# A change to a kernel

A Trainium2 kernel in raw Bass. Each change is traced through the code before it is run; then its result is given, and at the end why.

## The inputs

From the reference program:

~~~python
kernel_name = 'mk_gnn_preln_d4_gnn_r16_9e0f8b'
~~~

The reference program's inputs, by name, type and shape:

~~~text
x: float32 [6250, 96]
src: int32 [100000]
dst: int32 [100000]
L0_gnn_qW: float32 [96, 96]
L0_gnn_kW: float32 [96, 96]
L0_gnn_vW: float32 [96, 96]
L1_gnn_W: float32 [96, 96]
L1_gnn_b: float32 [96]
L3_gnn_W1: float32 [96, 96]
L3_gnn_b1: float32 [96]
L3_gnn_W2: float32 [96, 96]
L3_gnn_b2: float32 [96]
~~~

## The kernel

This version passes the check below. Parts that the changes do not touch are left out, as marked.

~~~python
from contextlib import ExitStack, contextmanager
import concourse.bass as bass
from concourse import mybir
ALU = mybir.AluOpType
ACT = mybir.ActivationFunctionType
AX = mybir.AxisListType
F32, F16, BF16, F8 = mybir.dt.float32, mybir.dt.float16, mybir.dt.bfloat16, mybir.dt.float8e4
I32, U8 = mybir.dt.int32, mybir.dt.uint8
P = 128
NODES, EDGES, D, HEADS = 6250, 100000, 96, 4
DH = D // HEADS
TILES = -(-NODES // P)
LAST = NODES - (TILES - 1) * P
GROUP = 2 * P
GROUPS = -(-NODES // GROUP)
WIDE = GROUPS * GROUP
PAIRS = (TILES + 1) // 2
BTILES = 2 * PAIRS
RUN = 36
CAP = P * RUN
SCAN = 125
CHUNK = 5
CHUNKS = GROUPS // CHUNK
AV = D + HEADS + 1
RING = 7
BODIES = TILES // RING
PANEL = TILES * P
LO = 2048.0
SCALE = 64.0
EXACT = 16.0
EPS_LN, EPS_ATT, EPS_MSG = 1e-5, 1e-8, 1e-7
STEPS, ALPHA, BETA = 10, 0.1, 0.9
THETA = BETA ** STEPS + ALPHA * sum(BETA ** i for i in range(STEPS))
class Sig:
    def __init__(self, ctx, nc, name):
        self.sem = ctx.enter_context(nc.semaphore(name))
        self.count = 0
        self.frames = []
    def now(self, more=0):
        value = self.count + more
        for i, per in self.frames:
            if per:
                value = i * per + value
        return self, value
    def by(self, ins, n=1):
        ins.then_inc(self.sem, n)
        self.count += n
        return self.now()
def wait(eng, *tokens):
    for sig, value in tokens:
        if not isinstance(value, int) or value > 0:
            eng.wait_ge(sig.sem, value)
def settle(eng, spare):
    eng.sem_inc(spare.sem, 1)
class Net:
    def __init__(self, nc, ctx):
        self.nc = nc
        self.v, self.a, self.pe, self.pool, self.sp = nc.vector, nc.scalar, nc.tensor, nc.gpsimd, nc.sync
        self.sigs = []
        def sig(name):
            self.sigs.append((name, Sig(ctx, nc, name)))
            return self.sigs[-1][1]
        self.sv, self.sa, self.se, self.sg = sig("sv"), sig("sa"), sig("se"), sig("sg")
        self.ld = sig("ld")
        self.kv = [sig("kv0"), sig("kv1")]
        self.row = sig("row")
        self.stored = sig("stored")
        self.spare = Sig(ctx, nc, "spare")
        self.used = sig("used")
        self.free = sig("free")
        self.done = sig("done")
        self.ring = [sig(f"ring{r}") for r in range(RING)]
        for s, start in ((self.se, 1), (self.stored, 1), (self.used, RING - 1), (self.free, RING),
                         (self.done, RING)):
            self.pe.sem_inc(s.sem, start)
            s.count = start
    def buf(self, ctx, name, shape, dt):
        return ctx.enter_context(self.nc.sbuf_tensor(name, shape, dt))
    def bank(self, ctx, name, dt=F32):
        return ctx.enter_context(self.nc.psum_tensor(name, [P, 2048 // mybir.dt.size(dt)], dt))
    def V(self, ins):
        return self.sv.by(ins)
    def A(self, ins):
        return self.sa.by(ins)
    def E(self, ins):
        return self.se.by(ins)
    def G(self, ins):
        return self.sg.by(ins)
    def meet(self, *engines):
        own = [(self.v, self.sv), (self.a, self.sa), (self.pe, self.se), (self.pool, self.sg)]
        for e in engines:
            for _, s in own:
                wait(e, s.now())
    @contextmanager
    def loop(self, trips, **per):
        start = {n: s.count for n, s in self.sigs}
        with self.nc.Fori(0, trips) as i:
            for n, s in self.sigs:
                s.frames.append((i, per.get(n, 0)))
            yield i
        found = {n: s.count - start[n] for n, s in self.sigs if s.count != start[n]}
        if found != per:
            raise ValueError(f"increments in one pass: {found}")
        for n, s in self.sigs:
            s.frames.pop()
            s.count = start[n] + trips * per.get(n, 0)
def over(ap, n):
    return ap.unsqueeze(2).to_broadcast([ap.shape[0], ap.shape[1], n])
def under(ap, n):
    return ap.unsqueeze(1).to_broadcast([ap.shape[0], n, ap.shape[1]])
def layernorm_relu(n, s):
    v, a = n.v, n.a
    m, var, rstd = s.col
    n.meet(v, a)
    t = n.V(v.tensor_reduce(m[:], s.X[:], AX.X, ALU.add))
    wait(v, t)
    t = n.V(v.tensor_scalar(m[:], m[:], 1.0 / D, None, ALU.mult))
    wait(v, t)
    t = n.V(v.tensor_tensor(s.H[:], s.X[:], over(m[:], D), ALU.subtract))
    wait(a, t)
    t = n.A(a.square(s.T, s.H[:]))
    wait(v, t)
    t = n.V(v.tensor_reduce(var[:], s.T, AX.X, ALU.add))
    wait(v, t)
    t = n.V(v.tensor_scalar(var[:], var[:], 1.0 / D, EPS_LN, ALU.mult, ALU.add))
    t = inv_sqrt(n, rstd, var, t)
    wait(v, t)
    return n.V(v.scalar_tensor_tensor(s.H[:], s.H[:], 0.0, over(rstd[:], D), ALU.max, ALU.mult))
def inv_sqrt(n, y, x, t):
    wait(n.a, t)
    t = n.A(n.a.sqrt(y[:], x[:]))
    wait(n.v, t)
    return n.V(n.v.reciprocal(y[:], y[:]))
def linear(n, s, name, src, w, cols, bias, finish, **per):
    a, pe, nc = n.a, n.pe, n.nc
    rows_in = D + 1 if bias else D
    n.meet(n.v, a, pe, n.pool)
    with ExitStack() as ctx:
        tr = [n.bank(ctx, f"{name}_tr{i}") for i in range(2)]
        mm = [n.bank(ctx, f"{name}_mm{i}") for i in range(4)]
        with n.loop(BODIES, **per) as i:
            n.meet(n.v, a, pe)
            t = n.A(a.activation(s.stage[:], src[:, bass.ts(i, RING), :], ACT.Copy))
            wait(pe, t)
            moved = []
            for j in range(RING):
                t = n.E(pe.transpose(tr[j // 4][0:D, (j % 4) * P:(j % 4 + 1) * P], s.stage[:, j, :], s.ident[:]))
                if j in (3, RING - 1):
                    wait(a, t)
                    moved.append(n.A(a.activation(s.aT[0:D, (j // 4) * 4 * P:(j + 1) * P],
                                                  tr[j // 4][0:D, 0:(j % 4 + 1) * P], ACT.Copy)))
            ends = []
            for j in range(RING):
                if j in (0, 4):
                    wait(pe, moved[j // 4])
                if j >= 4:
                    wait(pe, ends[j - 4])
                o = mm[j % 4][:, 0:cols]
                t = n.E(pe.matmul(o, s.aT[0:rows_in, j * P:(j + 1) * P], w[0:rows_in, 0:cols], start=True, stop=True))
                ends.append(finish(i, j, o, t))
    n.meet(n.v, a, pe, n.pool)
def bucket_edges(n, s, src_in, dst_in):
    v, a, pe, pool, sp, nc = n.v, n.a, n.pe, n.pool, n.sp, n.nc
    with ExitStack() as ctx:
        dall = n.buf(ctx, "dall", [SCAN, EDGES // SCAN], I32)
        below = n.buf(ctx, "below", [SCAN, GROUPS], F32)
        junk = n.buf(ctx, "junk", [SCAN, EDGES // SCAN], BF16)
        first_f = n.buf(ctx, "first_f", [1, GROUPS], F32)
        first = n.buf(ctx, "first", [1, GROUPS], I32)
        es = n.buf(ctx, "es", [P, GROUPS, RUN], I32)
        ed = n.buf(ctx, "ed", [P, GROUPS, RUN], I32)
        ti = n.buf(ctx, "ti", [P, GROUPS, RUN], I32)
        base = n.buf(ctx, "base", [P, GROUPS], F32)
        valid = n.buf(ctx, "valid", [P, GROUPS, RUN], F32)
        tile1 = n.buf(ctx, "tile1", [P, GROUPS, RUN], F32)
        sloc = n.buf(ctx, "sloc", [P, GROUPS, RUN], F32)
        dloc = n.buf(ctx, "dloc", [P, GROUPS, RUN], F32)
        keep = n.buf(ctx, "keep", [P, TILES, RUN], BF16)
        bt = n.buf(ctx, "bt", [P, TILES, RUN], BF16)
        seen = n.buf(ctx, "seen", [P, TILES, RUN], BF16)
# ... lines 181 to 183 left out
        vals = n.buf(ctx, "vals", [P, RUN, 2, TILES], BF16)
        pc = n.bank(ctx, "pc")
        pp = n.bank(ctx, "pp")
        po = n.bank(ctx, "po")
        sp.dma_start(dall[:], dst_in.rearrange("(p e) -> p e", p=SCAN)).then_inc(n.ld.sem, 16)
        n.ld.count += 16
        wait(v, n.ld.now())
        for g in range(GROUPS):
            t = n.V(v.tensor_scalar(junk[:], dall[:], float(g * GROUP), None, ALU.is_lt, ALU.add,
# ... lines 193 to 201 left out
        for g in range(GROUPS):
            at = sp.value_load(first[0:1, g:g + 1], min_val=0, max_val=EDGES - CAP)
            for buf_, arr in ((es, src_in), (ed, dst_in)):
                sp.dma_start(buf_[:, g, :], arr[bass.ds(at, CAP)].rearrange("(p r) -> p r", p=P)).then_inc(n.ld.sem, 16)
        n.ld.count += 32 * GROUPS
        t = n.G(pool.iota(base[:], [[GROUP, GROUPS]], base=0, channel_multiplier=0,
# ... lines 208 to 211 left out
        n.V(v.memset(keep[:, :, 0:1], 0.0))
        wait(v, n.ld.now())
        t = n.V(v.tensor_tensor(dloc[:], ed[:], over(base[:], RUN), ALU.subtract))
        wait(v, t)
# ... lines 216 to 229 left out
        with n.loop(GROUPS, sv=5 + RUN, sg=2, se=1 + RUN, sa=1) as g:
# ... lines 231 to 270 left out
def attention_and_adjacency(n, s):
    v, a, pe, pool, sp = n.v, n.a, n.pe, n.pool, n.sp
    with ExitStack() as ctx:
        ix = [n.buf(ctx, f"ix{i}", [P, GROUPS], I32) for i in range(2)]
        sd = [n.buf(ctx, f"sd{i}", [P, 2, GROUPS], F32) for i in range(2)]
        q3 = [n.buf(ctx, f"q3_{i}", [P, 3, D], BF16) for i in range(2)]
        kv = [n.buf(ctx, f"kv_{i}", [P, GROUPS, 2 * D], F32) for i in range(2)]
        row = [n.buf(ctx, f"row_{i}", [P, WIDE], F8) for i in range(2)]
        col = [n.buf(ctx, f"col_{i}", [P, 2 * GROUPS, P], F8) for i in range(2)]
# ... lines 280 to 284 left out
        sc = [n.buf(ctx, f"sc{i}", [P, CHUNK * HEADS], F32) for i in range(2)]
        wv = [n.buf(ctx, f"wv{i}", [P, CHUNK, AV], F32) for i in range(2)]
        rden = n.buf(ctx, "rden", [P, HEADS], F32)
        most = n.buf(ctx, "most", [P, 2 * (GROUPS // 2 + 1)], F32)
# ... lines 289 to 299 left out
        PER = dict(sv=178, sa=58, se=220, sg=2, kv0=16 * GROUPS, kv1=16 * GROUPS, row=64, stored=1)
        with n.loop(PAIRS, **PER) as i:
            n.meet(v, a, pe)
            t_kvread = [None, None]
            end_row, end_col, q_in, sd_in = [None, None], [None, None], [None, None], [None, None]
            wait(v, n.stored.now())
            wait(a, n.stored.now())
            kv_here = [n.kv[b].now(16 * GROUPS) for b in range(2)]
            for b in range(2):
# ... lines 309 to 315 left out
            for c in range(n_ch + 3):
# ... lines 317 to 413 left out
                if 2 <= c <= n_ch + 1:
# ... lines 415 to 430 left out
                    if e % CHUNKS == CHUNKS - 1:
                        wait(v, summed[e], n.sv.now())
                        t = n.V(v.tensor_scalar(rden[:], pr[:, D:D + HEADS], EPS_ATT, None, ALU.add))
                        wait(v, t)
# ... lines 435 to 438 left out
                        pr_read = n.V(v.tensor_copy(s.odeg[:, bass.ds(2 * i + b, 1)], pr[:, AV - 1:AV]))
            wait(v, n.sv.now())
            t = n.V(v.tensor_reduce(rden[:, 0:1], most[:], AX.X, ALU.max))
            wait(v, t)
            n.V(v.tensor_tensor(s.most[:], s.most[:], rden[:, 0:1], ALU.max))
            for b in range(2):
# ... lines 445 to 448 left out
                n.row.by(sp.dma_start(s.t_d[2 * i + b, :, :], col[b][:].bitcast(U8).rearrange("p m e -> p (m e)")), 16)
            wait(sp, n.row.now())
            sp.sem_inc(n.stored.sem, 1)
            n.stored.count += 1
            for b in range(2):
                sig, value = t_kvread[b]
                wait(pool, (sig, value - PER["sv"]))
                t = n.G(pool.tensor_copy(ix[b][:], s.idx[:, 2 * i + b, :]))
                wait(pool, t)
# ... lines 458 to 462 left out
        for e in (v, a, pe, pool, sp):
            wait(e, n.row.now())
def aggregate(n, s, ps, panels, U, cols, finish):
    pe, sp = n.pe, n.sp
    mat = s.t_d if panels else s.c_d
    if not panels:
        wait(sp, n.done.now())
    def body(i):
        used0, free0, done0 = n.used.now(), n.free.now(), n.done.now()
        for r in range(RING):
            if panels or r == RING - 1:
                wait(sp, (n.done, done0[1] + (r + 1) - RING))
            else:
                wait(sp, (n.used, used0[1] + (r + 1) - (RING - 1)))
            settle(sp, n.spare)
            slot = s.ring[:, r, :]
            if panels:
                src = mat[RING * i + r, :, 0:PANEL]
                n.ring[r].by(sp.dma_start(slot, src), 16)
            else:
                src = mat[r * RING:(r + 1) * RING, :, bass.ds(i * (RING * P), RING * P)].rearrange("t p e -> p t e")
                n.ring[r].by(sp.dma_start(slot.rearrange("p (t e) -> p t e", t=RING), src), 16)
        w8 = s.ring[:].bitcast(F8)
        if panels:
            for r in range(RING):
                wait(pe, n.ring[r].now(), (n.free, free0[1] + (r + 1) - RING))
                settle(pe, n.spare)
                w = w8[:, r, :].rearrange("p (k e) -> p k e", e=P)
                for k in range(TILES):
                    t = pe.matmul(ps[r][:, 0:cols], w[:, k, :], U[:, k, 0:cols], start=k == 0, stop=k == TILES - 1)
                t = n.done.by(t)
                finish(i, r, ps[r], t)
        else:
            ends = []
            for r in range(RING):
                wait(pe, n.ring[r].now())
                settle(pe, n.spare)
                w = w8[:, r, :].rearrange("p (t j e) -> p t j e", t=RING, j=RING)
                for q in range(RING):
                    for j in range(RING):
                        if r == 0 and q == 0:
                            wait(pe, (n.free, free0[1] + (j + 1) - RING))
                            settle(pe, n.spare)
                        t = pe.matmul(ps[j][:, 0:cols], w[:, q, j, :], U[:, r * RING + q, 0:cols],
                                      start=r == q == 0, stop=r == q == RING - 1)
                        if r == q == RING - 1:
                            ends.append(n.done.by(t))
                if r < RING - 1:
                    n.used.by(t)
            for j in range(RING):
                finish(i, j, ps[j], ends[j])
    return body
def split16(n, src, U, at, t):
    v, a = n.v, n.a
    hi = U[:, :, at:at + D]
    wait(a, t)
    t = n.A(a.activation(hi, src, ACT.Copy))
    wait(v, t)
    t = n.V(v.tensor_tensor(src, src, hi, ALU.subtract))
    wait(a, t)
    return n.A(a.activation(U[:, :, at + D:at + 2 * D], src, ACT.Copy, scale=LO))
def softmax_layer(n, s, ps):
    v, a = n.v, n.a
    t_h = layernorm_relu(n, s)
    with ExitStack() as ctx:
        cols = 4 * D + 1
        U = n.buf(ctx, "u1", [P, TILES, cols], F16)
        lo = [n.buf(ctx, f"lo1_{j}", [P, 2, D], F32) for j in range(RING)]
        dn = [n.buf(ctx, f"dn1_{j}", [P, 2, D], F32) for j in range(RING)]
        e = [n.buf(ctx, f"e1_{j}", [P, D], F32) for j in range(RING)]
        Y = n.buf(ctx, "y1", [P, TILES, D], F32)
        n.V(v.memset(U[:, :, cols - 1:cols], 1.0))
        wait(a, t_h)
        t = n.A(a.activation(s.T, s.H[:], ACT.Exp))
        wait(v, t)
        t = n.V(v.scalar_tensor_tensor(Y[:], s.H[:], 0.25, s.T, ALU.mult, ALU.mult))
        split16(n, s.T, U, 0, t)
        split16(n, Y[:], U, 2 * D, t)
        def finish(i, j, p_, t):
            tile = bass.ds(RING * i + j, 1)
            sums = p_[:, 0:4 * D].rearrange("p (w h d) -> p w h d", w=2, h=2)
            wait(a, t)
            t = n.A(a.activation(lo[j][:], sums[:, :, 1, :], ACT.Copy, scale=1.0 / LO))
            wait(v, t)
            t = n.V(v.tensor_tensor(dn[j][:], lo[j][:], sums[:, :, 0, :], ALU.add))
            n.free.by(v.tensor_copy(s.ideg[:, tile], p_[:, cols - 1:cols]))
            wait(v, t)
            n.V(v.tensor_scalar(e[j][:], dn[j][:, 0, :], 0.5, EPS_MSG, ALU.is_gt, ALU.mult))
            t = n.V(v.tensor_scalar(lo[j][:, 0, :], dn[j][:, 0, :], 0.5, None, ALU.max))
            wait(v, t)
            t = n.V(v.reciprocal(lo[j][:, 0, :], lo[j][:, 0, :]))
            wait(v, t)
            t = n.V(v.scalar_tensor_tensor(dn[j][:, 1, :], dn[j][:, 1, :], 4.0, lo[j][:, 0, :], ALU.mult, ALU.mult))
            wait(v, t)
            t = n.V(v.tensor_tensor(dn[j][:, 1, :], dn[j][:, 1, :], e[j][:], ALU.add))
            wait(v, t)
            n.V(v.tensor_tensor(s.T[:, tile, :], dn[j][:, 1, :].unsqueeze(1), s.H[:, tile, :], ALU.add))
        n.meet(v, a, n.pe)
        body = aggregate(n, s, ps, False, U, cols, finish)
        with n.loop(BODIES, used=RING - 1, free=RING, done=RING, sv=7 * RING, sa=RING,
                    **{f"ring{r}": 16 for r in range(RING)}) as i:
            n.meet(v, a)
            body(i)
        n.meet(v, a, n.pe, n.pool)
def appnp_layer(n, s, ps):
    v, a, pe = n.v, n.a, n.pe
    t_h = layernorm_relu(n, s)
    rs, rc, g = s.col
    wait(v, t_h)
    t = n.V(v.tensor_scalar(rs[:], s.odeg[:, 0:TILES], 1.0, None, ALU.max))
    t = n.V(v.tensor_scalar(rc[:], s.ideg[:], 1.0, None, ALU.max))
    inv_sqrt(n, rs, rs, t)
    t = inv_sqrt(n, rc, rc, t)
    with ExitStack() as ctx:
        Ua = n.buf(ctx, "u2a", [P, TILES, 2 * D], F16)
        Ub = n.buf(ctx, "u2b", [P, TILES, 2 * D], F16)
        UF = n.buf(ctx, "u2f", [P, TILES, D], F32)
        lo = [n.buf(ctx, f"lo2_{j}", [P, D], F32) for j in range(RING)]
        z = [n.buf(ctx, f"z2_{j}", [P, D], F32) for j in range(RING)]
        uf = [n.buf(ctx, f"uf2_{j}", [P, D], F32) for j in range(RING)]
        res = [n.buf(ctx, f"r2_{j}", [P, D], F32) for j in range(RING)]
        wait(v, t)
        t = n.V(v.scalar_tensor_tensor(g[:], rs[:], BETA, rc[:], ALU.mult, ALU.mult))
        t = n.V(v.scalar_tensor_tensor(s.T, s.H[:], SCALE, over(rc[:], D), ALU.mult, ALU.mult))
        wait(v, t)
        t = n.V(v.tensor_scalar(s.H[:], s.T, ALPHA, None, ALU.mult))
        split16(n, s.T, Ua, 0, t)
        def finish_into(Un):
            def finish(i, j, p_, t):
                tile = bass.ds(RING * i + j, 1)
                wait(a, t)
                t = n.A(a.activation(lo[j][:], p_[:, D:2 * D], ACT.Copy, scale=1.0 / LO))
                wait(v, t)
                t = n.free.by(v.tensor_tensor(z[j][:], lo[j][:], p_[:, 0:D], ALU.add))
                wait(v, t)
                t = n.V(v.scalar_tensor_tensor(uf[j][:], z[j][:], g[:, tile], s.H[:, tile, :].rearrange("p a d -> p (a d)"),
                                               ALU.mult, ALU.add))
                wait(a, t)
                n.A(a.activation(UF[:, tile, :], uf[j][:].unsqueeze(1), ACT.Copy))
                hi = Un[:, tile, 0:D].rearrange("p a d -> p (a d)")
                t = n.A(a.activation(hi, uf[j][:], ACT.Copy))
                wait(v, t)
                t = n.V(v.tensor_tensor(res[j][:], uf[j][:], hi, ALU.subtract))
                wait(a, t)
                n.A(a.activation(Un[:, tile, D:2 * D].rearrange("p a d -> p (a d)"), res[j][:], ACT.Copy, scale=LO))
            return finish
        per = dict(free=RING, done=RING, sv=2 * RING, sa=4 * RING,
                   **{f"ring{r}": 16 for r in range(RING)})
        with n.loop(STEPS // 2, **{k: 2 * BODIES * c for k, c in per.items()}):
            for U, Un in ((Ua, Ub), (Ub, Ua)):
                n.meet(pe)
                settle(pe, n.spare)
                body = aggregate(n, s, ps, True, U, 2 * D, finish_into(Un))
                with n.loop(BODIES, **per) as i:
                    n.meet(v, a)
                    body(i)
        n.meet(v, a, pe, n.pool)
        t = n.V(v.reciprocal(rc[:], rc[:]))
        wait(v, t)
        t = n.V(v.scalar_tensor_tensor(s.T, UF[:], 1.0 / (SCALE * THETA), over(rc[:], D), ALU.mult, ALU.mult))
        wait(v, t)
        n.V(v.tensor_tensor(s.X[:], s.X[:], s.T, ALU.add))
        n.meet(v, a, pe, n.pool)
def gcn_layer(n, s, ps):
    v, a, pe = n.v, n.a, n.pe
    t_h = layernorm_relu(n, s)
    deg, dinv, g = s.col
    wait(v, t_h)
    t = n.V(v.tensor_scalar(deg[:], s.ideg[:], 1.0, None, ALU.add))
    t = inv_sqrt(n, dinv, deg, t)
    wait(v, t)
    ring_per = dict(used=RING - 1, free=RING, done=RING, **{f"ring{r}": 16 for r in range(RING)})
    with ExitStack() as ctx:
        U = n.buf(ctx, "u3", [P, TILES, 3 * D], F16)
        UD = n.buf(ctx, "ud3", [P, TILES, D], F32)
        lo = [n.buf(ctx, f"lo3_{j}", [P, D], F32) for j in range(RING)]
        z = [n.buf(ctx, f"z3_{j}", [P, D], F32) for j in range(RING)]
        n.V(v.tensor_scalar(g[:], dinv[:], 1.0 / SCALE, None, ALU.mult))
        t = n.V(v.scalar_tensor_tensor(UD[:], s.H[:], SCALE, over(dinv[:], D), ALU.mult, ALU.mult))
        wait(v, t)
        t = n.V(v.tensor_copy(s.T, UD[:]))
        split16(n, s.T, U, 0, t)
        def close(i, j, t, scale):
            tile = bass.ds(RING * i + j, 1)
            wait(v, t)
            t = n.V(v.tensor_tensor(z[j][:], z[j][:], UD[:, tile, :].rearrange("p a d -> p (a d)"), ALU.add))
            wait(v, t)
            n.V(v.tensor_scalar(s.T[:, tile, :].rearrange("p a d -> p (a d)"), z[j][:], scale[:, tile], None, ALU.mult))
        def finish1(i, j, p_, t):
            wait(a, t)
            t = n.A(a.activation(lo[j][:], p_[:, D:2 * D], ACT.Copy, scale=1.0 / LO))
            wait(v, t)
            t = n.free.by(v.tensor_tensor(z[j][:], lo[j][:], p_[:, 0:D], ALU.add))
            close(i, j, t, g)
        n.meet(v, a, pe)
        body = aggregate(n, s, ps, False, U, 2 * D, finish1)
        with n.loop(BODIES, sv=2 * RING, sa=RING, **ring_per) as i:
            n.meet(v, a)
            body(i)
        n.meet(v, a, pe, n.pool)
    return g
def gcn_second(n, s, ps):
    v, a, pe = n.v, n.a, n.pe
    _, dinv, _ = s.col
    ring_per = dict(used=RING - 1, free=RING, done=RING, **{f"ring{r}": 16 for r in range(RING)})
    with ExitStack() as ctx:
        U = n.buf(ctx, "u4", [P, TILES, 3 * D], BF16)
        UD = n.buf(ctx, "ud4", [P, TILES, D], F32)
        lo = [n.buf(ctx, f"lo4_{j}", [P, D], F32) for j in range(RING)]
        z = [n.buf(ctx, f"z4_{j}", [P, D], F32) for j in range(RING)]
        t = n.V(v.tensor_tensor(UD[:], s.H[:], over(dinv[:], D), ALU.mult))
        wait(v, t)
        t = n.V(v.tensor_copy(s.T, UD[:]))
        for part in range(3):
            o = U[:, :, part * D:(part + 1) * D]
            wait(a, t)
            t = n.A(a.activation(o, s.T, ACT.Copy))
            if part < 2:
                wait(v, t)
                t = n.V(v.tensor_tensor(s.T, s.T, o, ALU.subtract))
        def finish(i, j, p_, t):
            tile = bass.ds(RING * i + j, 1)
            wait(a, t)
            t = n.A(a.activation(lo[j][:], p_[:, 2 * D:3 * D], ACT.Copy))
            wait(v, t)
            t = n.V(v.tensor_tensor(z[j][:], lo[j][:], p_[:, D:2 * D], ALU.add))
            wait(v, t)
            t = n.free.by(v.tensor_tensor(z[j][:], z[j][:], p_[:, 0:D], ALU.add))
            wait(v, t)
            t = n.V(v.tensor_tensor(z[j][:], z[j][:], UD[:, tile, :].rearrange("p a d -> p (a d)"), ALU.add))
            wait(v, t)
            n.V(v.tensor_scalar(s.T[:, tile, :].rearrange("p a d -> p (a d)"), z[j][:], dinv[:, tile], None, ALU.mult))
        n.meet(v, a, pe)
        body = aggregate(n, s, ps, False, U, 3 * D, finish)
        with n.loop(BODIES, sv=3 * RING, sa=RING, **ring_per) as i:
            n.meet(v, a)
            body(i)
        n.meet(v, a, pe, n.pool)
class Store:
    pass
def add_to_x(n, s):
    def finish(i, j, p_, t):
        x = s.X[:, bass.ds(RING * i + j, 1), :].rearrange("p a d -> p (a d)")
        wait(n.v, t)
        return n.V(n.v.tensor_tensor(x, p_, x, ALU.add))
    return finish
def relu_to_h(n, s):
    def finish(i, j, p_, t):
        wait(n.a, t)
        return n.A(n.a.activation(s.H[:, bass.ds(RING * i + j, 1), :].rearrange("p a d -> p (a d)"), p_, ACT.Relu))
    return finish
def relu_add_to_x(n, s):
    def finish(i, j, p_, t):
        x = s.X[:, bass.ds(RING * i + j, 1), :].rearrange("p a d -> p (a d)")
        wait(n.v, t)
        return n.V(n.v.scalar_tensor_tensor(x, p_, 0.0, x, ALU.max, ALU.add))
    return finish
def split_q_keep_kv(n, s, kvall, qf):
    def finish(i, j, p_, t):
        tile = bass.ds(RING * i + j, 1)
        v, a = n.v, n.a
        wait(v, t, n.sv.now())
        n.V(v.tensor_copy(kvall[:, tile, :].rearrange("p a d -> p (a d)"), p_[:, D:3 * D]))
        t_read = n.V(v.tensor_copy(qf[:], p_[:, 0:D]))
        t = t_read
        for part in range(3):
            o = s.q3[:, tile, part, :].rearrange("p a d -> p (a d)")
            wait(v, t)
            t = n.V(v.tensor_copy(o, qf[:]))
            if part < 2:
                wait(v, t)
                t = n.V(v.tensor_tensor(qf[:], qf[:], o, ALU.subtract))
        return t_read
    return finish
def gnn(nc, x_in, src_in, dst_in, qw, kw, vw, w1, b1, w31, b31, w32, b32, out):
    with ExitStack() as top:
        n = Net(nc, top)
        v, a, pe, pool, sp = n.v, n.a, n.pe, n.pool, n.sp
        s = Store()
        s.kv_d = nc.dram_tensor("kv_rows", [NODES, 2 * D], F32).ap()
        s.c_d = nc.dram_tensor("adjacency", [BTILES, P, WIDE], U8).ap()
        s.t_d = nc.dram_tensor("adjacency_t", [BTILES, P, WIDE], U8).ap()
        s.X = n.buf(top, "X", [P, TILES, D], F32)
        s.H = n.buf(top, "H", [P, TILES, D], F32)
        s.R = n.buf(top, "T", [P, BTILES, D], F32)
        s.T = s.R[:, 0:TILES, :]
        s.ident = n.buf(top, "ident", [P, P], F32)
        s.identb = n.buf(top, "identb", [P, P], BF16)
        s.count1 = n.buf(top, "count1", [P, GROUP], BF16)
        s.tri = n.buf(top, "tri", [P, P], BF16)
        s.ones = n.buf(top, "ones", [P, P], F32)
        s.odeg = n.buf(top, "odeg", [P, BTILES], F32)
        s.ideg = n.buf(top, "ideg", [P, TILES], F32)
        s.most = n.buf(top, "most_all", [P, 1], F32)
        s.full = n.buf(top, "full", [P, 1], F32)
        s.filled = n.buf(top, "filled", [1, 1], F32)
        s.col = [n.buf(top, f"col{i}", [P, TILES], F32) for i in range(3)]
        s.stage = n.buf(top, "stage", [P, RING, D], F32)
        s.aT = n.buf(top, "aT", [P, RING * P], F32)
        wq = n.buf(top, "wq", [D, 3 * D], F32)
        wl = [n.buf(top, f"wl{i}", [D + 1, D], F32) for i in range(3)]
        t = n.V(v.memset(s.X[:, TILES - 1, :], 0.0))
        for i, w in enumerate((qw, kw, vw)):
            sp.dma_start(wq[:, i * D:(i + 1) * D], w).then_inc(n.ld.sem, 16)
        for b_, w, bias in zip(wl, (w1, w31, w32), (b1, b31, b32)):
            sp.dma_start(b_[0:D, :], w).then_inc(n.ld.sem, 16)
            sp.dma_start(b_[D:D + 1, :], bias.rearrange("(a n) -> a n", a=1)).then_inc(n.ld.sem, 16)
        sp.dma_start(s.X[:, 0:TILES - 1, :],
                     x_in[0:NODES - LAST, :].rearrange("(k p) f -> p k f", p=P)).then_inc(n.ld.sem, 16)
        wait(sp, t)
        sp.dma_start(s.X[0:LAST, TILES - 1, :], x_in[NODES - LAST:NODES, :]).then_inc(n.ld.sem, 16)
        n.ld.count += 16 * 11
        t_loaded = n.ld.now()
        n.G(pool.memset(s.ones[:], 1.0))
        n.G(pool.memset(s.ident[:], 0.0))
# ... lines 778 to 780 left out
        n.G(pool.affine_select(out=s.ident[:], in_=s.ident[:], compare_op=ALU.not_equal, fill=1.0, base=0,
                               pattern=[[-1, P]], channel_multiplier=1))
# ... lines 783 to 790 left out
        with ExitStack() as ctx:
            s.q3 = n.buf(ctx, "q3", [P, BTILES, 3, D], BF16)
            s.slots = n.buf(ctx, "slots", [P, 2, BTILES, GROUPS], F32)
            s.idx = n.buf(ctx, "idx", [P, BTILES, GROUPS], I32)
            s.slotmax = n.buf(ctx, "slotmax", [P, BTILES * GROUPS], BF16)
            n.V(v.memset(s.q3[:, TILES:BTILES, :, :], 0.0))
            n.V(v.memset(s.slots[:, :, TILES:BTILES, :], 0.0))
            with ExitStack() as c2:
                kvall = n.buf(c2, "kvall", [P, TILES, 2 * D], F32)
                qf = n.buf(c2, "qf", [P, D], F32)
                linear(n, s, "qkv", s.H, wq, 3 * D, False, split_q_keep_kv(n, s, kvall, qf),
                       sv=7 * RING, sa=3, se=2 * RING)
                wait(sp, n.sv.now())
                sp.dma_start(s.kv_d[0:NODES - LAST, :].rearrange("(k p) f -> p k f", p=P),
                             kvall[:, 0:TILES - 1, :]).then_inc(n.ld.sem, 16)
                sp.dma_start(s.kv_d[NODES - LAST:NODES, :], kvall[0:LAST, TILES - 1, :]).then_inc(n.ld.sem, 16)
                n.ld.count += 32
                for e in (v, pool, sp, a):
                    wait(e, n.ld.now())
            bucket_edges(n, s, src_in, dst_in)
            attention_and_adjacency(n, s)
        t = n.V(v.tensor_tensor(s.X[:], s.X[:], s.H[:], ALU.add))
        wait(v, t)
        n.V(v.tensor_tensor(s.X[:], s.X[:], s.T, ALU.add))
        with ExitStack() as ctx:
            s.ring = n.buf(ctx, "ring", [P, RING, PANEL], U8)
            with ExitStack() as banks:
                ps = [n.bank(banks, f"sum1_{j}") for j in range(RING)]
                softmax_layer(n, s, ps)
            linear(n, s, "l1", s.T, wl[0], D, True, add_to_x(n, s), sv=RING, sa=3, se=2 * RING)
            with ExitStack() as banks:
                ps = [n.bank(banks, f"sum2_{j}") for j in range(RING)]
                appnp_layer(n, s, ps)
                gcn_layer(n, s, ps)
            linear(n, s, "l3a", s.T, wl[1], D, True, relu_to_h(n, s), sa=3 + RING, se=2 * RING)
            with ExitStack() as banks:
                ps = [n.bank(banks, f"sum3_{j}") for j in range(RING)]
                gcn_second(n, s, ps)
            linear(n, s, "l3b", s.T, wl[2], D, True, relu_add_to_x(n, s), sv=RING, sa=3, se=2 * RING)
        wait(sp, n.sv.now())
        sp.dma_start(out[0:NODES - LAST, :].rearrange("(k p) f -> p k f", p=P), s.X[:, 0:TILES - 1, :]).then_inc(n.ld.sem, 16)
        sp.dma_start(out[NODES - LAST:NODES, :], s.X[0:LAST, TILES - 1, :]).then_inc(n.ld.sem, 16)
        n.ld.count += 32
        wait(sp, n.ld.now())
_INS = ["x", "src", "dst", "L0_gnn_qW", "L0_gnn_kW", "L0_gnn_vW", "L1_gnn_W", "L1_gnn_b",
        "L3_gnn_W1", "L3_gnn_b1", "L3_gnn_W2", "L3_gnn_b2"]
_OUTS = [((NODES, D), "float32")]
def kernel(**inputs):
    import numpy as np
    import concourse.bacc as bacc
    from concourse.bass_utils import run_bass_kernel_spmd as run
    nc = bacc.Bacc("TRN2", target_bir_lowering=False, num_devices=1)
    arrays, args = {}, []
    for name in _INS:
        arr = np.ascontiguousarray(inputs[name])
        arrays[f"in_{name}_dram"] = arr
        args.append(nc.dram_tensor(f"in_{name}_dram", arr.shape, mybir.dt.from_np(arr.dtype), kind="ExternalInput").ap())
    for i, (shape, dtype) in enumerate(_OUTS):
        args.append(nc.dram_tensor(f"out_{i}_dram", shape, mybir.dt.from_np(np.dtype(dtype)), kind="ExternalOutput").ap())
    gnn(nc, *args)
    r = run(nc, [arrays], core_ids=[0])
    return r.results[0]["out_0_dram"]
~~~

## The check

Each version is built for the chip and then run in the instruction-level simulator with its race detector on. The run must end, and the outputs must be finite and agree with the reference within bounds. A version can fail by a data race, a semaphore race, a deadlock, NaN or inf, wrong values, a read of memory that it has not written, or a refusal by the build. The simulator fills memory that was never written with NaN and refuses most reads of bytes that still belong to an earlier tile.

## Change 1, to the kernel above

~~~diff
--- before.py
+++ after.py
@@ -19,6 +19,7 @@
 RUN = 36
 CAP = P * RUN
 SCAN = 125
+COLS = EDGES // SCAN
 CHUNK = 5
 CHUNKS = GROUPS // CHUNK
 AV = D + HEADS + 1
@@ -94,6 +95,9 @@
     @contextmanager
     def loop(self, trips, **per):
         start = {n: s.count for n, s in self.sigs}
+        if self.se.frames:
+            for e in (self.v, self.a, self.pe, self.pool, self.sp):
+                settle(e, self.spare)
         with self.nc.Fori(0, trips) as i:
             for n, s in self.sigs:
                 s.frames.append((i, per.get(n, 0)))
@@ -162,9 +166,9 @@
 def bucket_edges(n, s, src_in, dst_in):
     v, a, pe, pool, sp, nc = n.v, n.a, n.pe, n.pool, n.sp, n.nc
     with ExitStack() as ctx:
-        dall = n.buf(ctx, "dall", [SCAN, EDGES // SCAN], I32)
+        dall = n.buf(ctx, "dall", [SCAN, COLS], I32)
         below = n.buf(ctx, "below", [SCAN, GROUPS], F32)
-        junk = n.buf(ctx, "junk", [SCAN, EDGES // SCAN], BF16)
+        junk = n.buf(ctx, "junk", [SCAN, COLS], BF16)
         first_f = n.buf(ctx, "first_f", [1, GROUPS], F32)
         first = n.buf(ctx, "first", [1, GROUPS], I32)
         es = n.buf(ctx, "es", [P, GROUPS, RUN], I32)
@@ -521,7 +525,7 @@
     t = n.V(v.tensor_tensor(src, src, hi, ALU.subtract))
     wait(a, t)
     return n.A(a.activation(U[:, :, at + D:at + 2 * D], src, ACT.Copy, scale=LO))
-def softmax_layer(n, s, ps):
+def softmax_dense(n, s, ps):
     v, a = n.v, n.a
     t_h = layernorm_relu(n, s)
     with ExitStack() as ctx:
@@ -564,8 +568,8 @@
             n.meet(v, a)
             body(i)
         n.meet(v, a, n.pe, n.pool)
-def appnp_layer(n, s, ps):
-    v, a, pe = n.v, n.a, n.pe
+def appnp_begin(n, s):
+    v = n.v
     t_h = layernorm_relu(n, s)
     rs, rc, g = s.col
     wait(v, t_h)
@@ -573,6 +577,24 @@
     t = n.V(v.tensor_scalar(rc[:], s.ideg[:], 1.0, None, ALU.max))
     inv_sqrt(n, rs, rs, t)
     t = inv_sqrt(n, rc, rc, t)
+    wait(v, t)
+    n.V(v.scalar_tensor_tensor(g[:], rs[:], BETA, rc[:], ALU.mult, ALU.mult))
+    t = n.V(v.scalar_tensor_tensor(s.T, s.H[:], SCALE, over(rc[:], D), ALU.mult, ALU.mult))
+    wait(v, t)
+    return n.V(v.tensor_scalar(s.H[:], s.T, ALPHA, None, ALU.mult))
+def appnp_end(n, s, u):
+    v = n.v
+    rc = s.col[1]
+    t = n.V(v.reciprocal(rc[:], rc[:]))
+    wait(v, t)
+    t = n.V(v.scalar_tensor_tensor(s.T, u, 1.0 / (SCALE * THETA), over(rc[:], D), ALU.mult, ALU.mult))
+    wait(v, t)
+    n.V(v.tensor_tensor(s.X[:], s.X[:], s.T, ALU.add))
+    n.meet(v, n.a, n.pe, n.pool)
+def appnp_dense(n, s, ps):
+    v, a, pe = n.v, n.a, n.pe
+    t = appnp_begin(n, s)
+    g = s.col[2]
     with ExitStack() as ctx:
         Ua = n.buf(ctx, "u2a", [P, TILES, 2 * D], F16)
         Ub = n.buf(ctx, "u2b", [P, TILES, 2 * D], F16)
@@ -581,11 +603,6 @@
         z = [n.buf(ctx, f"z2_{j}", [P, D], F32) for j in range(RING)]
         uf = [n.buf(ctx, f"uf2_{j}", [P, D], F32) for j in range(RING)]
         res = [n.buf(ctx, f"r2_{j}", [P, D], F32) for j in range(RING)]
-        wait(v, t)
-        t = n.V(v.scalar_tensor_tensor(g[:], rs[:], BETA, rc[:], ALU.mult, ALU.mult))
-        t = n.V(v.scalar_tensor_tensor(s.T, s.H[:], SCALE, over(rc[:], D), ALU.mult, ALU.mult))
-        wait(v, t)
-        t = n.V(v.tensor_scalar(s.H[:], s.T, ALPHA, None, ALU.mult))
         split16(n, s.T, Ua, 0, t)
         def finish_into(Un):
             def finish(i, j, p_, t):
@@ -611,33 +628,31 @@
         with n.loop(STEPS // 2, **{k: 2 * BODIES * c for k, c in per.items()}):
             for U, Un in ((Ua, Ub), (Ub, Ua)):
                 n.meet(pe)
-                settle(pe, n.spare)
                 body = aggregate(n, s, ps, True, U, 2 * D, finish_into(Un))
                 with n.loop(BODIES, **per) as i:
                     n.meet(v, a)
                     body(i)
         n.meet(v, a, pe, n.pool)
-        t = n.V(v.reciprocal(rc[:], rc[:]))
-        wait(v, t)
-        t = n.V(v.scalar_tensor_tensor(s.T, UF[:], 1.0 / (SCALE * THETA), over(rc[:], D), ALU.mult, ALU.mult))
-        wait(v, t)
-        n.V(v.tensor_tensor(s.X[:], s.X[:], s.T, ALU.add))
-        n.meet(v, a, pe, n.pool)
-def gcn_layer(n, s, ps):
-    v, a, pe = n.v, n.a, n.pe
+        appnp_end(n, s, UF[:])
+def gcn_begin(n, s):
+    v = n.v
     t_h = layernorm_relu(n, s)
     deg, dinv, g = s.col
     wait(v, t_h)
     t = n.V(v.tensor_scalar(deg[:], s.ideg[:], 1.0, None, ALU.add))
     t = inv_sqrt(n, dinv, deg, t)
     wait(v, t)
+    n.V(v.tensor_scalar(g[:], dinv[:], 1.0 / SCALE, None, ALU.mult))
+def gcn_dense(n, s, ps):
+    v, a, pe = n.v, n.a, n.pe
+    gcn_begin(n, s)
+    _, dinv, g = s.col
     ring_per = dict(used=RING - 1, free=RING, done=RING, **{f"ring{r}": 16 for r in range(RING)})
     with ExitStack() as ctx:
         U = n.buf(ctx, "u3", [P, TILES, 3 * D], F16)
         UD = n.buf(ctx, "ud3", [P, TILES, D], F32)
         lo = [n.buf(ctx, f"lo3_{j}", [P, D], F32) for j in range(RING)]
         z = [n.buf(ctx, f"z3_{j}", [P, D], F32) for j in range(RING)]
-        n.V(v.tensor_scalar(g[:], dinv[:], 1.0 / SCALE, None, ALU.mult))
         t = n.V(v.scalar_tensor_tensor(UD[:], s.H[:], SCALE, over(dinv[:], D), ALU.mult, ALU.mult))
         wait(v, t)
         t = n.V(v.tensor_copy(s.T, UD[:]))
@@ -660,8 +675,7 @@
             n.meet(v, a)
             body(i)
         n.meet(v, a, pe, n.pool)
-    return g
-def gcn_second(n, s, ps):
+def gcn_second_dense(n, s, ps):
     v, a, pe = n.v, n.a, n.pe
     _, dinv, _ = s.col
     ring_per = dict(used=RING - 1, free=RING, done=RING, **{f"ring{r}": 16 for r in range(RING)})
@@ -809,29 +823,210 @@
                     wait(e, n.ld.now())
             bucket_edges(n, s, src_in, dst_in)
             attention_and_adjacency(n, s)
-        t = n.V(v.tensor_tensor(s.X[:], s.X[:], s.H[:], ALU.add))
-        wait(v, t)
-        n.V(v.tensor_tensor(s.X[:], s.X[:], s.T, ALU.add))
         with ExitStack() as ctx:
-            s.ring = n.buf(ctx, "ring", [P, RING, PANEL], U8)
-            with ExitStack() as banks:
-                ps = [n.bank(banks, f"sum1_{j}") for j in range(RING)]
-                softmax_layer(n, s, ps)
-            linear(n, s, "l1", s.T, wl[0], D, True, add_to_x(n, s), sv=RING, sa=3, se=2 * RING)
-            with ExitStack() as banks:
-                ps = [n.bank(banks, f"sum2_{j}") for j in range(RING)]
-                appnp_layer(n, s, ps)
-                gcn_layer(n, s, ps)
-            linear(n, s, "l3a", s.T, wl[1], D, True, relu_to_h(n, s), sa=3 + RING, se=2 * RING)
-            with ExitStack() as banks:
-                ps = [n.bank(banks, f"sum3_{j}") for j in range(RING)]
-                gcn_second(n, s, ps)
-            linear(n, s, "l3b", s.T, wl[2], D, True, relu_add_to_x(n, s), sv=RING, sa=3, se=2 * RING)
-        wait(sp, n.sv.now())
-        sp.dma_start(out[0:NODES - LAST, :].rearrange("(k p) f -> p k f", p=P), s.X[:, 0:TILES - 1, :]).then_inc(n.ld.sem, 16)
-        sp.dma_start(out[NODES - LAST:NODES, :], s.X[0:LAST, TILES - 1, :]).then_inc(n.ld.sem, 16)
+            pf = n.bank(ctx, "pf")
+            high = n.buf(ctx, "high", [1, 1], F32)
+            fits = n.buf(ctx, "fits", [1, 1], I32)
+            wait(pe, n.sv.now())
+            t = n.E(pe.matmul(pf[0:1, 0:P], s.most[:], s.ident[:], start=True, stop=True))
+            wait(v, t)
+            t = n.V(v.tensor_reduce(high[:], pf[0:1, 0:P], AX.X, ALU.max))
+            wait(v, t)
+            t = n.V(v.tensor_scalar(high[:], high[:], EXACT, None, ALU.is_le))
+            wait(v, t)
+            t = n.V(v.tensor_scalar(s.filled[:], s.filled[:], float(EDGES), None, ALU.is_equal))
+            wait(v, t)
+            t = n.V(v.tensor_tensor(fits[:], s.filled[:], high[:], ALU.mult))
+            for e in (v, a, pe, pool, sp):
+                wait(e, t)
+            dense = nc.values_load(fits[0:1, 0:1], min_val=0, max_val=1)
+            n.meet(v, a, pe, pool, sp)
+        before = [sig.count for _, sig in n.sigs]
+        with nc.If(dense > 0):
+            dense_layers(n, s, wl, out)
+        for (_, sig), count in zip(n.sigs, before):
+            sig.count = count
+        with nc.Else():
+            edge_layers(n, s, wq, wl, src_in, dst_in, out)
+def add_attention(n, s):
+    t = n.V(n.v.tensor_tensor(s.X[:], s.X[:], s.H[:], ALU.add))
+    wait(n.v, t)
+    n.V(n.v.tensor_tensor(s.X[:], s.X[:], s.T, ALU.add))
+def store_x(n, s, out):
+    wait(n.sp, n.sv.now())
+    n.sp.dma_start(out[0:NODES - LAST, :].rearrange("(k p) f -> p k f", p=P),
+                   s.X[:, 0:TILES - 1, :]).then_inc(n.ld.sem, 16)
+    n.sp.dma_start(out[NODES - LAST:NODES, :], s.X[0:LAST, TILES - 1, :]).then_inc(n.ld.sem, 16)
+    n.ld.count += 32
+    wait(n.sp, n.ld.now())
+def dense_layers(n, s, wl, out):
+    add_attention(n, s)
+    with ExitStack() as ctx:
+        s.ring = n.buf(ctx, "ring", [P, RING, PANEL], U8)
+        with ExitStack() as banks:
+            ps = [n.bank(banks, f"sum1_{j}") for j in range(RING)]
+            softmax_dense(n, s, ps)
+        linear(n, s, "l1", s.T, wl[0], D, True, add_to_x(n, s), sv=RING, sa=3, se=2 * RING)
+        with ExitStack() as banks:
+            ps = [n.bank(banks, f"sum2_{j}") for j in range(RING)]
+            appnp_dense(n, s, ps)
+            gcn_dense(n, s, ps)
+        linear(n, s, "l3a", s.T, wl[1], D, True, relu_to_h(n, s), sa=3 + RING, se=2 * RING)
+        with ExitStack() as banks:
+            ps = [n.bank(banks, f"sum3_{j}") for j in range(RING)]
+            gcn_second_dense(n, s, ps)
+        linear(n, s, "l3b", s.T, wl[2], D, True, relu_add_to_x(n, s), sv=RING, sa=3, se=2 * RING)
+    store_x(n, s, out)
+class Edges:
+    def __init__(self, n, s, ctx, src_in, dst_in):
+        self.n, self.s = n, s
+        self.src = n.buf(ctx, "e_src", [SCAN, COLS], I32)
+        self.dst = n.buf(ctx, "e_dst", [SCAN, COLS], I32)
+        self.ix = n.buf(ctx, "e_ix", [SCAN, 2], I32)
+        self.rel = n.buf(ctx, "e_rel", [SCAN, 1], F32)
+        self.hot = n.buf(ctx, "e_hot", [SCAN, P], F32)
+        self.count0 = n.buf(ctx, "e_count0", [SCAN, P], F32)
+        self.row = n.buf(ctx, "e_row", [SCAN, 3 * D], F32)
+        self.msg = n.buf(ctx, "e_msg", [SCAN, 2 * D + 1], F32)
+        self.sc = n.buf(ctx, "e_sc", [SCAN, HEADS], F32)
+        self.acc = n.buf(ctx, "e_acc", [P, TILES, 2 * D + 1], F32)
+        self.ps = n.bank(ctx, "e_ps")
+        self.m_d = n.nc.dram_tensor("e_pairs", [TILES * P, 2 * D + 1], F32).ap()
+        self.u_d = n.nc.dram_tensor("e_rows", [TILES * P, D], F32).ap()
+        for b, arr in ((self.src, src_in), (self.dst, dst_in)):
+            n.sp.dma_start(b[:], arr.rearrange("(p e) -> p e", p=SCAN)).then_inc(n.ld.sem, 16)
         n.ld.count += 32
-        wait(sp, n.ld.now())
+        n.V(n.v.tensor_scalar(self.count0[:], s.count1[0:SCAN, 0:P], 1.0, None, ALU.subtract))
+        wait(n.v, n.ld.now())
+        wait(n.pool, n.ld.now())
+    def publish(self, table, rows):
+        n = self.n
+        n.meet(n.sp)
+        n.sp.dma_start(table.rearrange("(k p) f -> p k f", p=P), rows).then_inc(n.ld.sem, 16)
+        n.ld.count += 16
+        for e in (n.v, n.a, n.pool):
+            wait(e, n.ld.now())
+    def sum(self, loads, key, width, message=None, **per):
+        n, s = self.n, self.s
+        v, a, pe, pool = n.v, n.a, n.pe, n.pool
+        acc = self.acc[:, :, 0:width]
+        n.meet(v, a, pe, pool)
+        n.V(v.memset(acc, 0.0))
+        per = {"sv": per.get("sv", 0) + 1 + 3 * TILES, "sa": per.get("sa", 0), "se": TILES,
+               "sg": len(loads), "kv0": 16 * len(loads)}
+        with n.loop(COLS, **{k: c for k, c in per.items() if c}) as e:
+            n.meet(v, a, pe, pool)
+            for m, (table, index, into) in enumerate(loads):
+                t = n.G(pool.tensor_copy(self.ix[:, m:m + 1], index[:, bass.ds(e, 1)]))
+                wait(pool, t)
+                settle(pool, n.spare)
+                n.kv[0].by(pool.indirect_dma_start(into, None, table, bass.IndirectOffsetOnAxis(
+                    ap=self.ix[:, m:m + 1], axis=0)), 16)
+            n.V(v.tensor_copy(self.rel[:], key[:, bass.ds(e, 1)]))
+            wait(v, n.kv[0].now())
+            wait(a, n.kv[0].now())
+            wait(pe, n.kv[0].now())
+            if message is not None:
+                message()
+            with n.loop(TILES, sv=3, se=1) as b:
+                n.meet(v, pe)
+                t = n.V(v.tensor_scalar(self.hot[:], self.count0[:], self.rel[:], None, ALU.is_equal))
+                wait(pe, t)
+                tp = n.E(pe.matmul(self.ps[:, 0:width], self.hot[:], self.msg[:, 0:width], start=True, stop=True))
+                wait(v, t)
+                n.V(v.tensor_scalar(self.rel[:], self.rel[:], float(P), None, ALU.subtract))
+                wait(v, tp)
+                part = acc[:, bass.ds(b, 1), :].rearrange("p a d -> p (a d)")
+                n.V(v.tensor_tensor(part, part, self.ps[:, 0:width], ALU.add))
+        n.meet(v, a, pe, pool)
+def edge_layers(n, s, wq, wl, src_in, dst_in, out):
+    v, a, nc = n.v, n.a, n.nc
+    with ExitStack() as ctx:
+        qkv = n.buf(ctx, "e_all", [P, TILES, 3 * D], F32)
+        def keep(i, j, p_, t):
+            wait(a, t)
+            return n.A(a.activation(qkv[:, bass.ds(RING * i + j, 1), :].rearrange("p a d -> p (a d)"), p_, ACT.Copy))
+        linear(n, s, "e_qkv_lin", s.H, wq, 3 * D, False, keep, sa=3 + RING, se=2 * RING)
+        q_d = nc.dram_tensor("e_qkv", [TILES * P, 3 * D], F32).ap()
+        n.meet(n.sp)
+        n.sp.dma_start(q_d.rearrange("(k p) f -> p k f", p=P), qkv[:]).then_inc(n.ld.sem, 16)
+        n.ld.count += 16
+        for e in (v, a, n.sp, n.pool):
+            wait(e, n.ld.now())
+    with ExitStack() as ctx:
+        E = Edges(n, s, ctx, src_in, dst_in)
+        E.q_d = q_d
+        kv = n.buf(ctx, "e_kv", [SCAN, 3 * D], F32)
+        wide = n.buf(ctx, "e_wide", [P, TILES, 2 * D + 1], F32)
+        def attend():
+            q, k, val = E.row[:, 0:D], kv[:, D:2 * D], kv[:, 2 * D:3 * D]
+            t = n.V(v.tensor_tensor(E.msg[:, 0:D], q, k, ALU.mult))
+            wait(v, t)
+            t = n.V(v.tensor_reduce(E.sc[:], E.msg[:, 0:D].rearrange("p (h d) -> p h d", d=DH), AX.X, ALU.add))
+            wait(v, t)
+            t = n.V(v.tensor_scalar(E.sc[:], E.sc[:], 10.0, -10.0, ALU.min, ALU.max))
+            wait(a, t)
+            t = n.A(a.activation(E.msg[:, D:D + HEADS], E.sc[:], ACT.Exp))
+            n.V(v.memset(E.msg[:, D + HEADS:AV], 1.0))
+            wait(v, t)
+            n.V(v.tensor_tensor(E.msg[:, 0:D].rearrange("p (h d) -> p h d", d=DH),
+                                val.rearrange("p (h d) -> p h d", d=DH), over(E.msg[:, D:D + HEADS], DH), ALU.mult))
+        E.sum([(E.q_d, E.src, E.row[:]), (E.q_d, E.dst, kv[:])], E.src, AV, attend, sv=5, sa=1)
+        den = wide[:, :, 0:HEADS]
+        t = n.V(v.tensor_scalar(den, E.acc[:, :, D:D + HEADS], EPS_ATT, None, ALU.add))
+        wait(v, t)
+        t = n.V(v.reciprocal(den, den))
+        wait(v, t)
+        for h in range(HEADS):
+            t = n.V(v.tensor_tensor(s.T[:, :, h * DH:(h + 1) * DH], E.acc[:, :, h * DH:(h + 1) * DH],
+                                    den[:, :, h:h + 1].to_broadcast([P, TILES, DH]), ALU.mult))
+        n.V(v.tensor_copy(s.odeg[:, 0:TILES], E.acc[:, :, AV - 1]))
+        wait(v, t)
+        add_attention(n, s)
+        t = layernorm_relu(n, s)
+        wait(a, t)
+        t = n.A(a.activation(wide[:, :, 0:D], s.H[:], ACT.Exp))
+        wait(v, t)
+        n.V(v.tensor_tensor(wide[:, :, D:2 * D], s.H[:], wide[:, :, 0:D], ALU.mult))
+        n.V(v.memset(wide[:, :, 2 * D:2 * D + 1], 1.0))
+        E.publish(E.m_d, wide[:])
+        E.sum([(E.m_d, E.src, E.msg[:])], E.dst, 2 * D + 1)
+        e, m = wide[:, :, 0:D], wide[:, :, D:2 * D]
+        den, num = E.acc[:, :, 0:D], E.acc[:, :, D:2 * D]
+        n.V(v.tensor_scalar(e, den, 0.5, EPS_MSG, ALU.is_gt, ALU.mult))
+        t = n.V(v.tensor_scalar(m, den, 0.5, None, ALU.max))
+        wait(v, t)
+        t = n.V(v.reciprocal(m, m))
+        wait(v, t)
+        t = n.V(v.tensor_tensor(m, m, num, ALU.mult))
+        wait(v, t)
+        t = n.V(v.tensor_tensor(m, m, e, ALU.add))
+        wait(v, t)
+        n.V(v.tensor_tensor(s.T, m, s.H[:], ALU.add))
+        n.V(v.tensor_copy(s.ideg[:], E.acc[:, :, 2 * D]))
+        linear(n, s, "e_l1", s.T, wl[0], D, True, add_to_x(n, s), sv=RING, sa=3, se=2 * RING)
+        appnp_begin(n, s)
+        with n.loop(STEPS, sv=1 + COLS * (1 + 3 * TILES) + 2, se=COLS * TILES, sg=COLS, kv0=16 * COLS, ld=16):
+            E.publish(E.u_d, s.T)
+            E.sum([(E.u_d, E.dst, E.msg[:, 0:D])], E.src, D)
+            t = n.V(v.tensor_tensor(s.T, E.acc[:, :, 0:D], over(s.col[2][:], D), ALU.mult))
+            wait(v, t)
+            n.V(v.tensor_tensor(s.T, s.T, s.H[:], ALU.add))
+        n.meet(v)
+        appnp_end(n, s, s.T)
+        gcn_begin(n, s)
+        dinv = s.col[1]
+        for name, w, finish, per in (("e_l3a", wl[1], relu_to_h, dict(sa=3 + RING)),
+                                     ("e_l3b", wl[2], relu_add_to_x, dict(sv=RING, sa=3))):
+            n.meet(v)
+            t = n.V(v.tensor_tensor(s.T, s.H[:], over(dinv[:], D), ALU.mult))
+            E.publish(E.u_d, s.T)
+            E.sum([(E.u_d, E.src, E.msg[:, 0:D])], E.dst, D)
+            t = n.V(v.tensor_tensor(s.T, s.T, E.acc[:, :, 0:D], ALU.add))
+            wait(v, t)
+            n.V(v.tensor_tensor(s.T, s.T, over(dinv[:], D), ALU.mult))
+            linear(n, s, name, s.T, w, D, True, finish(n, s), se=2 * RING, **per)
+    store_x(n, s, out)
 _INS = ["x", "src", "dst", "L0_gnn_qW", "L0_gnn_kW", "L0_gnn_vW", "L1_gnn_W", "L1_gnn_b",
         "L3_gnn_W1", "L3_gnn_b1", "L3_gnn_W2", "L3_gnn_b2"]
 _OUTS = [((NODES, D), "float32")]
~~~

### Trace

1. The hunks, in order.
- `COLS = EDGES // SCAN` is 800; `dall` and `junk` stay [125, 800].
- `Net.loop`: a nested loop is preceded by `settle` on five engines (semaphore `spare`).
- The layer functions are renamed; `appnp_begin`, `appnp_end` and `gcn_begin` are split out; one `settle(pe, n.spare)` is removed.
- `gnn`: new PSUM bank `pf`, buffers `high` and `fits`, an in-place write of `s.filled`, `nc.values_load` on all engines, `nc.If`/`nc.Else`, a reset of every `sig.count`.
- `dense_layers` holds the old tail.
- `Edges` and `edge_layers` are new: `e_*` buffers, bank `e_ps`, DRAM tables, semaphores `ld`, `kv0`, `sv`, `sa`, `se`, `sg`.

2. Loop counts, since `loop` raises on a mismatch while tracing. Both arms are traced.
- Inner `n.loop(TILES, sv=3, se=1)`: three `n.V` calls and one `n.E`. It leaves 147 on `sv` and 49 on `se`.
- COLS loop: `rel` copy 1 plus 147 equals `1 + 3 * TILES` = 148. `sg` is one per load, `kv0` 16 per load.
- `attend`: mult, reduce, clamp, memset, mult give `sv=5`; the Exp gives `sa=1`. These match.
- STEPS loop: memset 1, `COLS * 148`, two closing ops; `ld=16` from `publish`. This matches the declared line.
- `e_qkv_lin`: 1 stage copy, 2 `moved`, 7 `keep` give `sa=3 + RING`; 7 transposes and 7 matmuls give `se=14`.
No count raises.

3. Space in the edge arm, bytes per partition. Top level: X 18816, H 18816, R 19200, `stage` 2688, `aT` 3584, weights about 2300, constants about 3000: near 68400. First block: `e_all` 49×288×4 = 56448. Second block: `e_acc` and `e_wide` 37828 each, `e_src` and `e_dst` 3200 each, the rest under 4500: about 155000 in total, far under 208 KiB. PSUM: `linear` takes 6 banks, `e_ps` one, 7 of 8; `pf` is closed by then. A width of 193 or 288 fp32 fits one bank.

4. The refactored dense code. `appnp_begin` issues `wait(v, t)` on the `rc` reciprocal, then `g`, `s.T`, `s.H` in the old order, and returns the token that `split16` waits on. `gcn_begin` writes `g` after `wait(v, t)`; `UD` follows and reads `dinv`, covered by that wait. Only the allocation order moved. The removed `settle(pe, ...)` carried no wait; it stood after `n.meet(pe)` and before the inner loop, and the new `settle` in `loop` fires there because `se.frames` holds the STEPS frame. `aggregate()` emits nothing between the two when `panels` is True, so TensorE sees the same sequence.

5. The `fits` block, operands. `s.most` [128, 1] is the stationary operand and `s.ident` [128, 128] the moving one, both fp32; the output is `pf[0:1, 0:128]` with `start=True`, so stale bits play no part. Who writes `s.most` first? The printed line `tensor_tensor(s.most, s.most, rden, max)` reads it, so its first write lies in omitted lines; `wait(pe, n.sv.now())` covers the last Vector update. `s.filled` has no printed writer: the deciding lines of `bucket_edges` and `gnn` are left out and nothing is assumed of them. The chain reduce, `is_le`, `is_equal`, mult has a `wait(v, t)` at each link, `high` included, as its token precedes the `filled` token on `sv`. `fits` is an int32 output of an SBUF-only Vector op.

6. Does `pf` collide with earlier PSUM users? It takes space freed by `attention_and_adjacency`. Vector reads there are covered by the `sv` wait. ScalarE reads in the last PAIRS trip are not named by `wait(pe, n.sv.now())`; every engine does wait on `n.row.now()`, the stores of `row` and `col`. Which ScalarE op comes last is in omitted lines, so this stays open.

7. The life of `fits` after the block. All five engines wait on `t` and then load `fits`. The following `n.meet(v, a, pe, pool, sp)` waits for `sv`, `sa`, `se`, `sg` at their present counts; the loads increment nothing, so these waits say nothing about the loads. `high` and `fits` are then freed at the stack position where `q3` began. In `dense_layers` the first allocation is `ring` [128, 7, 6272] U8, so slot 0 on partition 0 covers those bytes if the allocator reuses the freed top. Is the first write to slot 0 ordered after the loads of the other four engines?

8. The writer is SP in `aggregate` from `softmax_dense`: `wait(sp, n.done.now())`, then for r = 0, i = 0 `wait(sp, used0 + 1 - 6)`. `done` starts at 7 and `used` at 6, both raised by TensorE in `Net.__init__`; the waits ask for 7 and 1 and pass at once. SP's only other waits since `t` are the meet of step 7. So SP goes from its own load of `fits`, through the branch and the loop entry, straight to `sp.dma_start(slot...)` on `ring[:, 0, :]`. No printed semaphore runs from the Vector, Scalar, TensorE or Pool load of `fits` to that DMA. The Trainium skill, in "Trainium Architecture — The Big Picture", states that engines have their own instruction streams and synchronize only through semaphores. Whether `nc.If` or `nc.Fori` adds a barrier at entry the Trainium skill does not say; on the printed lines this is a read of `fits` unordered against a DMA write.

9. The same DMA against `high`. Written and read by Vector before `t`, and SP waited on `t`. That pair is closed by `wait(e, t)`.

10. The branch. The old version ran the dense tail unconditionally and passed. `dense` is 1 when the largest count is at most 16 and `filled` equals 100000; the latter depends on omitted lines. With `dense` = 1 the semaphore values in `dense_layers` continue from `before`, and the reset serves only the `Else` trace.

11. The edge arm, briefly, for `dense` = 0. Gathers into `E.row`, `kv`, `E.msg` follow `n.meet(v, a, pe, pool)` at each trip. In the inner loop trip b = 0 compares `rel` after `n.meet(v, pe)`; `hot` is rewritten in trip 1 only after `se` advanced; trip 48 reads `acc[:, 48]`. `publish` lets SP wait on all compute counts, and Pool waits on `ld` before gathering. `q_d` is fully written, 6272 rows. Two gathers share `kv0`, but the consumers ask for the full 32 more. This arm would run 13 sums of 800×49 inner trips, a risk of time-out.

12. Weighing. Build counts and space close (steps 2, 3). The edge arm probably does not execute. The first printed gap on the dense path is step 8: the `ring` slot 0 DMA over the freed `fits`, unordered with four register loads. It needs address reuse and no implicit barrier, so it is likely rather than certain. A refusal of the new control flow or an open item of steps 5 and 6 ranks below. The forecast is a data race.

Verdict before the run: it fails with a data race (chance of passing: 38 in 100).

### Result

The version failed with a data race.

~~~text
RaceCondition: Single-core race (core 0)
WRITE(ring) without proper synchronization with prior op READ(fits) which is Pool_sequencer instruction #3178, but this WRITE is only synchronized with Pool_sequencer instructions through #3172. The current op is SDMA packets on HWDGE queue of SP (qSPDynamicHW) engines 0,1,2,3,4,5,6,7,8,9,10,11,12,13,14,15 (#164 on engine 0).
Prior Instruction I-3308 :  PL TensorLoad wait:S[sv]>=5879 out=[R[Pool_tmp_load_fits_3307]] in=[dt.int32@fits_set:[[1, 1], [1, 1]]] 
Current Instruction I-3449 :  SP DMACopy out=[dt.uint8@ring_set:[[43904, 128], [896, 7], [1, 896]], R64[SP_bcreg0_lo:SP_bcreg0_hi]] in=[dt.uint8@adjacency_set:R[SP_tmp_3447][[6400, 128], [819200, 7], [1, 896]], R64[SP_bcreg0_lo:SP_bcreg0_hi]] queue=qSPDynamicHW mode=Copy oob_is_err=True cce_op=AluOpType.bypass single_packet=False ant_dge_precooked=True  update:S[ring0]+=16
~~~

## Trying a fix

Step 8: Pool's TensorLoad of `fits` (#3178) lies past #3172, the last Pool sequencer instruction ordered before SP's DMA (#164 on engine 0) into `ring`. A repair must order five loads or prevent reuse; allocating `fits` from `top` protects all five, and preceding `high` keeps allocations nested.

~~~diff
--- before.py
+++ after.py
@@ -826,6 +826,6 @@
         with ExitStack() as ctx:
             pf = n.bank(ctx, "pf")
+            fits = n.buf(top, "fits", [1, 1], I32)
             high = n.buf(ctx, "high", [1, 1], F32)
-            fits = n.buf(ctx, "fits", [1, 1], I32)
             wait(pe, n.sv.now())
             t = n.E(pe.matmul(pf[0:1, 0:P], s.most[:], s.ident[:], start=True, stop=True))
~~~

With `fits` held by `top`, neither arm can place a buffer over it, so no engine's load can meet a later write. `high` may still be reused, but SP waited on a later Vector token. The extra space is one small slot; the dense arm's largest layer stays near 183000 bytes, below 208 KiB. No semaphore count changes. The main remaining risk is a fault in the later dense code that this race hid. Chance of passing: 77 in 100.

The patched version passed the check.

The run confirms that the reuse of `fits` was the fault and that no further fault stops the check; the patched version was not run on a chip. The patch cures the fault, adds no wait and keeps the whole change, at the cost of one small slot held to the end. "A repair must order five loads" is one too many: SP's own load precedes its DMA in program order, so four need ordering.

## Why change 1 failed

The rule is in the Trainium skill, "Trainium Architecture — The Big Picture": engines have separate instruction streams and synchronize only through semaphores. In the old kernel the printed lines between `attention_and_adjacency(n, s)` and the allocation of `ring` hold no register read. A chip is exposed too: a late Pool load could take adjacency bytes as `dense` and pick another arm than the other engines (not run).

The trace in hindsight. Steps 7 and 8 decided it, and both hold. One number in step 11 is wrong: the edge arm would run 14 sums, not 13 (one for attention, one for the softmax layer, 10 for `STEPS` and two for the GCN layers); the verdict does not rest on it. The message settles both conditions of step 12: `ring` does cover `fits`, and neither `nc.If` nor the loop entry orders Pool's load before the DMA. It also settles step 10: the dense arm ran. It names only Pool among the four engines of step 8. Steps 5, 6 and 10 rested on left-out lines; the patched version keeps the `pf` and `s.filled` code and the check accepts it. The edge arm of step 11, with its time-out risk, is likely not run.

To carry over. When a small SBUF value is loaded into engine registers with `values_load` and its buffer is then freed, check what is allocated later over those bytes and whether a semaphore orders the load of every engine, except the one that issues the write, before the first write there.
